# A change to a kernel

A Trainium2 kernel in raw Bass. Each change is traced through the code before it is run; then its result is given, and at the end why.

## The inputs

The reference program's inputs, by name, type and shape:

~~~text
L0_attn_x: float32 [32, 256, 128]
L0_attn_W_in: float32 [512, 128]
L0_attn_conv_w: float32 [256, 1, 4]
L0_attn_conv_b: float32 [256]
L0_attn_W_x: float32 [288, 256]
L0_attn_W_dt: float32 [256, 256]
L0_attn_b_dt: float32 [256]
L0_attn_A_log: float32 [256, 16]
L0_attn_D: float32 [256]
L0_attn_W_out: float32 [128, 256]
L0_ffn_w_gate: float32 [128, 8]
L0_ffn_w1: float32 [8, 128, 256]
L0_ffn_w3: float32 [8, 128, 256]
L0_ffn_w2: float32 [8, 256, 128]
~~~

## The kernel

This version passes the check below. Parts that the changes do not touch are left out, as marked.

~~~python
import concourse.bass as bass
from concourse import mybir
from contextlib import ExitStack
F32 = mybir.dt.float32
F32R = mybir.dt.float32r
I32 = mybir.dt.int32
U32 = mybir.dt.uint32
ALU = mybir.AluOpType
ACT = mybir.ActivationFunctionType
AX_X = mybir.AxisListType.X
P = 128
BATCH, SEQ, D = 32, 256, 128
TOKENS = BATCH * SEQ
TILES = TOKENS // P
GROUP = 512
GROUPS = TOKENS // GROUP
GT = GROUP // P
SPG = GROUP // SEQ
INNER, STATE, TAPS = 256, 16, 4
HALVES = INNER // P
# ... lines 21 to 24 left out
FULL = PAIRS // SLOTS - 1
MIXED = EXPERTS // 2
MOE_TILES = FULL + MIXED + 1
# ... lines 28 to 38 left out
STEPS_A = 12
EXP_CAP = 40.0
SLOT3 = 3
REGION = TOKENS + SLOTS
CHUNKS = ((0, 1), (1, 3))
# ... lines 44 to 49 left out
STORED = (STEPS_A - 2) // 2
SUMS = ((6, 7), (0, 1, 2, 3, 4, 5))
EARLY = (6, 7)
# ... lines 53 to 60 stand in the diff
    yt_dram = nc.dram_tensor("moe_out", (PAIRS, D), F32, kind="Internal").ap()
    ctx = ExitStack()
    with ctx:
        def sb(name, shape, dt=F32):
            return ctx.enter_context(nc.sbuf_tensor(name, shape, dt))
        def pb(name):
            return ctx.enter_context(nc.psum_tensor(name, [P, 2 * GROUP], F32))
        def sem(name):
            return ctx.enter_context(nc.semaphore(name))
        xacc = sb("xacc", [P, TILES, D])
        xnT = sb("xnT", [P, TOKENS])
        xn = sb("xn", [P, TILES * ROW])
# ... lines 73 to 79 stand in the diff
        bdt = sb("bdt", [P, HALVES])
        dsk = sb("dsk", [P, HALVES])
        dsk8 = sb("dsk8", [P, HALVES])
        wg = sb("wg", [P, EXPERTS])
        ident = sb("ident", [P, P])
# ... lines 85 to 87 left out
        dst_u = sb("dst_u", [P, MOE_TILES, GT], U32)
# ... lines 89 to 98 left out
        acc = sb("acc", [P, HALVES, GROUP])
        xc = sb("xc", [P, SLOT3, HALVES, GROUP])
        sz = sb("sz", [P, SLOT3, HALVES, GROUP])
        ebuf = sb("ebuf", [P, HALVES, GROUP])
        th = sb("th", [P, HALVES, GROUP])
        al = sb("al", [P, HALVES, GROUP])
        gbuf = sb("gbuf", [P, HALVES, GROUP])
# ... lines 106 to 112 stand in the diff
        wlox = sb("wlox", [P, 2 * HID], F32R)
        xhi = sb("xhi", [P, 2, SLOTS], F32R)
# ... lines 115 to 126 left out
        def flat(t):
            return t.rearrange("p a b -> p (a b)")
# ... lines 129 to 153 left out
        row_f = flat(al[:, :, :])[:, 960:960 + ENTRIES]
        pad_f = flat(al[:, :, :])[:, 1008:1016]
        st = flat(gbuf[:, :, :])[:, 0:QT * 6].rearrange("p (j s) -> p j s", s=6)
        mv = flat(gbuf[:, :, :])[:, 128:256].rearrange("p (q j s) -> p q j s", q=QUARTERS, s=2)
        var = flat(gbuf[:, :, :])[:, 256:320].rearrange("p (q j) -> p q j", q=QUARTERS)
        rst = flat(gbuf[:, :, :])[:, 320:384].rearrange("p (q j) -> p q j", q=QUARTERS)
        lnv = flat(gbuf[:, :, :])[:, 384:448].rearrange("p (q j) -> p q j", q=QUARTERS)
        nrt = flat(gbuf[:, :, :])[:, 448:448 + QT]
        rstd = sb("rstd", [P, QUARTERS, QT])
        shift = sb("shift", [P, QUARTERS, QT])
        def je(t):
# ... lines 165 to 171 stand in the diff
        inc = je(sz[:, 2, 1, :])
        m1 = gbuf[:, 1, 0:64]
# ... lines 174 to 177 left out
        cmp_m = flat(xc[:, 2, :, :])[:, 0:EXPERTS * STEPS_T].rearrange("p (e m) -> p e m", e=EXPERTS)
        cmp_t = flat(xc[:, 2, :, :])[:, 256:256 + ENTRIES * BINS].rearrange("p (t e) -> p t e", e=BINS)
        cmp_s = flat(y2[:, :, :])[:, 0:ENTRIES * BINS].rearrange("p (t e) -> p t e", e=BINS)
        tail = flat(xc[:, 2, :, :])[:, 896:896 + ENTRIES]
        at_t = flat(xc[:, 2, :, :])[:, 936:936 + ENTRIES]
        odd = flat(xc[:, 2, :, :])[:, 976:976 + ENTRIES]
        PA, PB, PC, PD = pb("PA"), pb("PB"), pb("PC"), pb("PD")
# ... lines 185 to 190 left out
        s_cst = sem("s_cst")
# ... lines 192 to 211 left out
        s_slot = sem("s_slot")
        s_eid = sem("s_eid")
        s_tab = sem("s_tab")
        s_scat = sem("s_scat")
        s_xr = sem("s_xr")
# ... lines 217 to 222 stand in the diff
        s_sz = sem("s_sz")
        s_u = sem("s_u")
        s_g = sem("s_g")
        s_abs = sem("s_abs")
        s_exp = sem("s_exp")
        s_ln = sem("s_ln")
        s_dt = sem("s_dt")
# ... lines 230 to 236 stand in the diff
        s_add = sem("s_add")
        s_w13 = [sem(f"s_w13_{b}") for b in range(2)]
# ... lines 239 to 255 left out
        s_yc = sem("s_yc")
# ... lines 257 to 304 left out
        def _(sp):
# ... lines 306 to 319 left out
            sp.dma_start(cw[:, :, :], conv_w.rearrange("(c p) o k -> p c (o k)", p=P)).then_inc(s_wld, 16)
            sp.dma_start(cb[:, :], conv_b.rearrange("(c p) -> p c", p=P)).then_inc(s_wld, 16)
# ... lines 322 to 370 left out
            for e in range(EXPERTS):
                row = entry(pad_i, e, EXPERTS * REGION - SLOTS)
                sp.dma_start(xs_dram[bass.ds(row, SLOTS), :].rearrange("(j p) d -> p j d", p=P),
                             zrow[:, :, :].broadcast_to([P, GT, ROW])).then_inc(s_fill, 16)
# ... lines 375 to 381 left out
            sp.wait_ge(s_xp, 12)
# ... lines 383 to 409 left out
            held = {t + 2: load_up_last(t + 2, t % 2)}
# ... lines 411 to 415 left out
            for k in STORES:
                sp.wait_ge(s_got[k], 16 * TOP_K)
                sp.wait_ge(s_add, 2 * k + 3)
                at = slice(k * BLOCK, (k + 1) * BLOCK)
# ... lines 420 to 426 left out
        @block.gpsimd
        def _(gp):
# ... lines 429 to 434 stand in the diff
            gp.iota(iot[:, 0:STEPS_T], [[SUB, STEPS_T]], base=0, channel_multiplier=0).then_inc(s_cst, 1)
            gp.iota(iot[:, 128:128 + EXPERTS], [[-1, EXPERTS]], base=EXPERTS, channel_multiplier=0).then_inc(s_cst, 1)
            gp.iota(iot[:, 256:256 + FULL], [[2, FULL]], base=0, channel_multiplier=0).then_inc(s_cst, 1)
            gp.iota(iot[:, 256 + FULL:256 + ENTRIES], [[1, 2 * MIXED + 1]], base=0, channel_multiplier=0).then_inc(s_cst, 1)
            gp.iota(iot[:, 320:320 + EXPERTS], [[REGION, EXPERTS]], base=0, channel_multiplier=0).then_inc(s_cst, 1)
            gp.iota(iot[:, 136:136 + STORED * BLOCK], [[TOP_K * P * BLOCK, STORED], [P, BLOCK]], base=0,
                    channel_multiplier=1).then_inc(s_cst, 1)
# ... lines 442 to 448 stand in the diff
                             base=0, pattern=[[-1, P]], channel_multiplier=1).then_inc(s_cst, 1)
            gp.tensor_copy(thr, iot[:, 0:STEPS_T]).then_inc(s_con, 1)
# ... lines 451 to 466 left out
            for g in ROWS_P:
                normalise(g)
                if g == 6:
                    gp.wait_ge(s_wld, 16 * 10)
                    for k in range(TAPS):
                        gp.tensor_scalar(tap_raw[:, k, :], win_raw[:, 0, :], cw[:, 0, k:k + 1], None, ALU.mult).then_inc(s_tapw, 1)
            def follow(i):
                if 21 <= i < 32:
                    gp.wait_ge(s_dve, TABLES_AT - 2 + 2 * (i - 21))
                elif 32 <= i < 34:
                    gp.wait_ge(s_cv, 3)
                elif i == 34:
                    gp.wait_ge(s_cv, 4)
                elif i == 35:
                    gp.wait_ge(s_taps, 2)
                elif 36 <= i < 38:
                    gp.wait_ge(s_dt, 1)
                elif i == 38:
                    gp.wait_ge(s_cv, 5)
                elif i >= 39:
                    gp.wait_ge(s_ch, min(1 + (i - 39) * CHAIN // 9, (STEPS_A - 2) * CHAIN))
            for n, (q0, qn) in enumerate(CHUNKS):
                gp.wait_ge(s_slot, n + 1)
# ... lines 490 to 499 left out
            for t in range(MOE_TILES):
                gp.wait_ge(s_dst, t + 1)
                gp.wait_ge(s_yc, t + 1)
                for j in range(slots(t) // P):
                    if j == 1:
                        gp.wait_ge(s_h1, min(t + 3, MOE_TILES))
                    elif j == 2:
                        gp.wait_ge(s_h3, min(t + 3, MOE_TILES))
                    elif j == 3:
                        gp.wait_ge(s_T, min(t + 4, MOE_TILES))
                    gp.indirect_dma_start(yt_dram, bass.IndirectOffsetOnAxis(ap=dst_u[:, t, j:j + 1], axis=0),
                                          yo[t % OUTS][:, j, :], None, bounds_check=PAIRS - 1, oob_is_err=False).then_inc(s_ys[t % OUTS], 16)
            for b in range(OUTS):
                gp.wait_ge(s_ys[b], 16 * sum(slots(t) // P for t in range(b, MOE_TILES, OUTS)))
# ... lines 514 to 527 left out
        def _(pe):
            def setup(r):
# ... lines 530 to 537 left out
                elif r == 3:
                    pe.wait_ge(s_wcp, 2)
                    pe.wait_ge(s_tapw, TAPS)
                    for k in range(TAPS):
                        last = pe.transpose(PB[:, k * P:(k + 1) * P], tap_raw[:, k, :], ident[:, :])
                elif r == 1:
                    pe.wait_ge(s_wcp, 3)
                    for ib in range(2):
                        pe.transpose(PB[:, ib * P:(ib + 1) * P], wo_raw[:, ib * P:(ib + 1) * P], ident[:, :])
                    for n, rows in enumerate((wxB, wxC)):
                        for ib in range(2):
                            at = 512 + (n * 2 + ib) * P
                            last = pe.matmul(PB[:, at:at + P], rows[:, ib * P:(ib + 1) * P], inv16, start=True, stop=True)
                else:
                    pe.wait_ge(s_wcp, 5)
                    for ib in range(2):
                        for kb in range(2):
# ... lines 555 to 561 stand in the diff
                q = g * GT // QT
                if q >= 2:
                    pe.wait_ge(s_lcp, q - 1)
                for j in range(GT * g, GT * g + GT):
                    at = logits_at(q) + (j - q * QT) * EXPERTS
                    last = pe.matmul(PC[:, at:at + P], xnT[:, j * P:(j + 1) * P],
                                     wg[:, :].unsqueeze(1).broadcast_to([P, P // EXPERTS, EXPERTS]),
                                     start=True, stop=True)
                last.then_inc(s_lg, 1)
            def ranks(n):
                q0, qn = CHUNKS[n]
                pe.wait_ge(s_msk, choices(n))
                m = msk[:, q0 * QT:(q0 + qn) * QT, :].rearrange("p j e -> p (j e)")
                at, to = q0 * QT * EXPERTS, (q0 + qn) * QT * EXPERTS
                pe.matmul(PD[:, at:to], tri, m, start=True, stop=True).then_inc(s_rk, 1)
                pe.matmul(PD[:, 512 + at:512 + to], ones_pp, m, start=True, stop=True).then_inc(s_rk, 1)
# ... lines 578 to 591 stand in the diff
                if b:
                    pe.wait_ge(s_sz, g + 1)
                else:
                    pe.wait_ge(s_add, g - 1)
                for j in range(GT):
                    for k in range(HALVES):
                        last = pe.matmul(PB[:, j * D:(j + 1) * D], y2[:, k, j * P:(j + 1) * P], WoT[:, k, :],
                                         start=(k == 0), stop=(k == 1))
                last.then_inc(s_out, 1)
            def project(g, slot, b):
                static = isinstance(g, int)
                pe.wait_ge(s_xc, g + 1)
                if not (static and g < 1):
# ... lines 605 to 607 left out
                for c_ in range(HALVES):
                    for k in range(HALVES):
                        last = pe.matmul(PC[:, c_ * GROUP:(c_ + 1) * GROUP], Wc[:, k, c_ * P:(c_ + 1) * P],
                                         xc[:, slot, k, :], start=(k == 0), stop=(k == 1))
                last.then_inc(s_u, 1)
            def source(g, at=0, n=GROUP):
                return xnT[:, bass.ds(g * GROUP + (GROUP + at), n)] if not isinstance(g, int) else \
# ... lines 615 to 623 stand in the diff
                for c_ in range(HALVES):
                    last = pe.matmul(PB[:, c_ * GROUP:(c_ + 1) * GROUP],
                                     WinT[:, INNER + c_ * P:INNER + (c_ + 1) * P], source(g), start=True, stop=True)
                last.then_inc(s_z, 1)
            def mix(g, slot, a, b, c, d):
                static = isinstance(g, int)
# ... lines 630 to 640 stand in the diff
                    if not (static and g + 1 < 1):
                        pe.wait_ge(s_sz, g + 1)
                    if d:
# ... lines 644 to 651 stand in the diff
                    pe.wait_ge(s_xnp, ROWS_P.index(g) + 1)
                elif g in ROWS_V:
# ... lines 654 to 658 left out
                for j in range(GT):
                    t = g * GT + j
                    at = (g % 2) * 512 + j * P
                    last = pe.transpose(PA[:, at:at + P], xn_row[:, t, 0:D], ident[:, :])
# ... lines 663 to 690 left out
            def transp(t, n, b, first):
# ... lines 692 to 695 left out
                for j in range(slots(t) // P):
                    last = pe.transpose(PD[:, j * P:(j + 1) * P], xs[b][:, j, 0:D], ident[:, :])
                last.then_inc(s_T, 1)
            def up(t, b, first):
                pe.wait_ge(s_wlo, t + 1)
                pe.wait_ge(s_xhi, t + 1)
                for m, (ps, free, done) in enumerate(((PA, s_sil, s_h1), (PB, s_hid, s_h3))):
                    if not first:
# ... lines 704 to 709 stand in the diff
                    out_c = [ps[:, c_ * SLOTS:(c_ + 1) * SLOTS] for c_ in range(HALVES)]
                    w_c = [slice(m * HID + c_ * P, m * HID + (c_ + 1) * P) for c_ in range(HALVES)]
# ... lines 712 to 737 left out
            def down(t, n, b, first):
# ... lines 739 to 743 left out
                if not first:
                    pe.wait_ge(s_yc, t)
                for j in range(slots(t) // P):
                    for k in range(HALVES):
                        last = pe.matmul(PD[:, 512 + j * D:512 + (j + 1) * D],
                                         hid[b][:, k * SLOTS + j * P:k * SLOTS + (j + 1) * P],
# ... lines 750 to 756 stand in the diff
            up(1, 1, False)
            transp(2, 1, 0, False)
# ... lines 759 to 766 left out
            for t in range(2 + (FULL - 4) // 2 * 2, MOE_TILES):
# ... lines 768 to 771 left out
                if t + 1 < MOE_TILES:
                    transp(t + 1, (t + 1) // 2, (t + 1) % 2, False)
                down(t - 1, (t - 1) // 2, (t - 1) % 2, False)
            pe.wait_ge(s_sil, MOE_TILES)
            convolved(STEPS_A)
            t = MOE_TILES - 1
            down(t, t // 2, t % 2, False)
# ... lines 779 to 787 stand in the diff
                pe.wait_ge(s_y2, GROUPS + h)
                for j in range(2 * h, 2 * h + 2):
                    at = h * GROUP + j * D
                    for k in range(HALVES):
                        last = pe.matmul(PB[:, at:at + D], y2[:, k, j * P:(j + 1) * P], WoT[:, k, :],
# ... lines 793 to 795 left out
        def _(act):
            act.preload_act_table_set("natural_log_exp_and_others")
            def setup(r):
                act.wait_ge(s_wtp, (0, 3, 1, 2).index(r) + 1)
                if r == 0:
                    act.activation(WinT[:, :], PB[:, 0:512], ACT.Copy).then_inc(s_wcp, 1)
                    act.activation(wdtT, PB[:, 512:1024].rearrange("p (a b) -> p a b", a=2), ACT.Copy).then_inc(s_wcp, 1)
                elif r == 3:
                    act.activation(Wtap[:, :, :], PB[:, 0:512].rearrange("p (a b) -> p a b", a=TAPS),
                                   ACT.Copy).then_inc(s_wcp, 1)
# ... lines 806 to 812 stand in the diff
                                   ACT.Copy).then_inc(s_wcp, 1)
                    act.activation(dsk8[:, :], dsk[:, :], ACT.Copy, scale=-8.0).then_inc(s_wcp, 1)
                    act.activation(nbdt[:, :], bdt[:, :], ACT.Copy, scale=-1.0).then_inc(s_wcp, 1)
                    act.activation(bdt05[:, :], bdt[:, :], ACT.Copy, scale=0.05).then_inc(s_wcp, 1)
            def softmax_exp(n):
                q0, qn = CHUNKS[n]
                J = slice(q0 * QT, (q0 + qn) * QT)
                act.wait_ge(s_dlt, choices(n))
                act.activation(den[:, J], dlt[:, J], ACT.Exp).then_inc(s_edl, 1)
            def normalise(g):
                q = g * GT // QT
                act.wait_ge(s_shift, q + 1)
                for t in range(g * GT, (g + 1) * GT):
                    at = slice(t - q * QT, t - q * QT + 1)
                    last = act.activation(xn_row[:, t, 0:D], xacc[:, t, :], ACT.Identity,
                                          bias=shift[:, q, at], scale=rstd[:, q, at])
                last.then_inc(s_xna, 1)
            def root(q):
# ... lines 831 to 833 left out
                act.activation(rst[:, q], lnv[:, q], ACT.Exp, scale=-0.5).then_inc(s_std, 1)
            def take(g):
                act.wait_ge(s_xt, g + 1)
                act.activation(xnT[:, g * GROUP:(g + 1) * GROUP], PA[:, (g % 2) * 512:(g % 2) * 512 + 512],
                               ACT.Copy).then_inc(s_xnT, 1)
# ... lines 839 to 865 left out
            take(13)
            normalise(15)
# ... lines 868 to 885 stand in the diff
                static = isinstance(g, int)
                nxt = (slot + 1) % SLOT3
                def conv():
                    act.wait_ge(s_xr, g + 2)
# ... lines 890 to 902 stand in the diff
                        act.wait_ge(s_ch, g * CHAIN - 2 * CHAIN + 1)
                    for c_ in range(HALVES):
                        last = act.activation(th[:, c_, :], ebuf[:, c_, :], ACT.Tanh, scale=0.05,
                                              bias=bdt05[:, c_:c_ + 1])
                    last.then_inc(s_th, 1)
                    act.wait_ge(s_th, g)
                    if not (static and g < 2):
                        act.wait_ge(s_ch, g * CHAIN - 2 * CHAIN + SCANNED)
                    act.activation(al[:, :, :], th[:, :, :], ACT.Relu, bias=room[:, :], scale=-0.5).then_inc(s_room, 1)
                    act.wait_ge(s_room, g)
                    act.activation(al[:, :, :], al[:, :, :], ACT.Copy, bias=0.99, scale=-1.0).then_inc(s_al, 1)
# ... lines 914 to 919 left out
                if b:
# ... lines 921 to 924 left out
                    for c_ in range(HALVES):
                        last = act.activation(ebuf[:, c_, :], PC[:, c_ * GROUP:(c_ + 1) * GROUP], ACT.Abs,
                                              bias=bdt[:, c_:c_ + 1])
                    last.then_inc(s_abs, 1)
                    act.wait_ge(s_abs, g + 1)
                    act.activation(ebuf[:, :, :], ebuf[:, :, :], ACT.Exp, scale=-1.0).then_inc(s_exp, 1)
                    act.wait_ge(s_exp, g + 1)
                    act.activation(ebuf[:, :, :], ebuf[:, :, :], ACT.Ln, bias=1.0).then_inc(s_ln, 1)
                    act.preload_act_table_set("silu_and_others")
# ... lines 934 to 947 stand in the diff
            def round_w(t, n, b, first):
                act.wait_ge(s_w13[b], n * 32 + 32)
                if not first:
                    act.wait_ge(s_h3, t - 1)
                act.activation(whi[:, b, :], w13[b], ACT.Copy).then_inc(s_whi, 1)
            def round_mixed(t, b):
# ... lines 954 to 957 left out
                act.activation(whix[:, :], w13x[m], ACT.Copy).then_inc(s_whix, 1)
# ... lines 959 to 969 left out
            def round_x(t, b):
                act.wait_ge(s_T, t + 1)
                act.activation(xhi[:, b, 0:slots(t)], PD[:, 0:slots(t)], ACT.Copy).then_inc(s_xhi, 1)
            def gate(t, first):
# ... lines 974 to 976 left out
                act.activation(halves(sil, t), halves(PA[:, :], t), ACT.Silu).then_inc(s_sil, 1)
            def tile_step(t, n, b, more):
# ... lines 979 to 981 left out
                if more and isinstance(t, int) and is_mixed(t + 1):
# ... lines 983 to 985 left out
            held = STEPS_A - 1
            mix(held, held % SLOT3, True, True, True, True, True)
            round_w(0, 0, 0, True)
            round_x(0, 0)
            act.wait_ge(s_z, held + 2)
# ... lines 991 to 998 stand in the diff
            gate(1, False)
            round_x(2, 0)
# ... lines 1001 to 1016 left out
        def _(ve):
            count = [0]
            def link(ins):
                count[0] += 1
                ins.then_inc(s_dve, 1)
                ve.wait_ge(s_dve, count[0])
            ve.sem_inc(s_add, 1)
            def spread(q, j0, j1):
                if j0 == 0:
                    ve.wait_ge(s_x[q] if q else s_x0, 16)
                for j in range(j0, j1):
                    if q == 0 and j == QT // 2:
                        ve.wait_ge(s_x[q], 16)
                    last = ve.bn_stats(st[:, j, :], xacc[:, q * QT + j, :])
                link(last)
            def variance(q):
# ... lines 1033 to 1035 left out
                ve.tensor_scalar(var[:, q], mv[:, q, :, 1], EPS, None, ALU.add).then_inc(s_var, 1)
                ve.wait_ge(s_var, q + 1)
            def factors(q):
# ... lines 1039 to 1042 left out
                ve.scalar_tensor_tensor(shift[:, q], mv[:, q, :, 0], -1.0, rstd[:, q],
                                        ALU.mult, ALU.mult).then_inc(s_shift, 1)
            def scale(g):
# ... lines 1046 to 1059 left out
            def take_logits(q):
                ve.wait_ge(s_lg, (q + 1) * QT // GT)
                at, Q = logits_at(q), slice(q * QT, (q + 1) * QT)
                ve.tensor_copy(L[:, Q, :], je(PC[:, at:at + QT * EXPERTS])).then_inc(s_lcp, 1)
# ... lines 1064 to 1066 left out
            def choose(n):
# ... lines 1068 to 1074 left out
                ve.tensor_tensor(msk[:, J, :], oh1[:, J, :], oh2[:, J, :], ALU.add).then_inc(s_msk, 1)
                ve.tensor_tensor(dlt[:, J], m2[:, J], m1[:, J], ALU.subtract).then_inc(s_dlt, 1)
            def place(n):
# ... lines 1078 to 1086 left out
                link(ve.tensor_tensor(tmp[:, J, :], tmp[:, J, :], je(PD[:, 0:512])[:, J, :], ALU.add))
                link(ve.tensor_tensor(tmp[:, J, :], tmp[:, J, :], reg0.unsqueeze(1).broadcast_to(shape), ALU.add))
                for k, oh in enumerate((oh1, oh2)):
                    link(ve.tensor_tensor(L2[:, J, :], oh[:, J, :], tmp[:, J, :], ALU.mult))
                    link(ve.reduce_sum(sf[:, k, J], L2[:, J, :], AX_X))
                ve.wait_ge(s_edl, n + 1)
                link(ve.tensor_scalar(c1[:, J], den[:, J], 1.0, None, ALU.add))
                link(ve.reciprocal(xn_row[:, J, SHARE], c1[:, J]))
                link(ve.tensor_tensor(xn_row[:, J, SHARE + 1], xn_row[:, J, SHARE], den[:, J], ALU.mult))
# ... lines 1096 to 1102 stand in the diff
                    ve.wait_ge(s_ch, g * CHAIN - CHAIN + n)
                if part == 0:
                    ve.wait_ge(s_th, g)
                    step(ve.scalar_tensor_tensor(gbuf[:, :, :], th[:, :, :], -1.0, xc[:, prv], ALU.add, ALU.mult))
                elif part == 1:
# ... lines 1108 to 1114 stand in the diff
                    after(3)
                    for c_ in range(HALVES):
                        last = ve.tensor_tensor_scan(hbuf[:, c_, :], al[:, c_, :], gbuf[:, c_, :], 0.0, ALU.mult, ALU.add)
                    step(last)
                elif part == 3:
                    after(4)
                    step(ve.scalar_tensor_tensor(hbuf[:, :, :], gates[:, 1:2, :].broadcast_to([P, HALVES, GROUP]), 1.0,
                                                 hbuf[:, :, :], ALU.add, ALU.mult))
                else:
# ... lines 1124 to 1130 left out
                    if part == 4:
                        ve.tensor_tensor(y2[:, :, :], hbuf[:, :, :], sz[:, prv], ALU.mult).then_inc(s_y2, 1)
                    else:
                        for h in range(2):
                            at = slice(h * SEQ, (h + 1) * SEQ)
                            ve.tensor_tensor(y2[:, :, at], hbuf[:, :, at], sz[:, prv, :, at], ALU.mult).then_inc(s_y2, 1)
            def softplus(g):
                ve.wait_ge(s_ln, g + 1)
                for c_ in range(HALVES):
# ... lines 1140 to 1158 stand in the diff
                if static and (g - 2) // 2 in EARLY:
                    ve.wait_ge(s_got[(g - 2) // 2], 16 * TOP_K)
                at = bass.ds(g * GT - 2 * GT, GT) if not static else slice((g - 2) * GT, (g - 1) * GT)
                ve.tensor_tensor(xacc[:, at, :], PB[:, 0:GROUP].rearrange("p (j d) -> p j d", j=GT),
# ... lines 1163 to 1197 stand in the diff
            factors(0)
            spread(1, 0, QT)
            variance(1)
            spread(2, 0, H)
            factors(1)
            spread(2, H, QT)
            variance(2)
            spread(3, 0, QT)
# ... lines 1206 to 1257 left out
            ve.tensor_scalar(tile_r[:, :], eid_f, -1.0, float(EXPERTS), ALU.mult, ALU.add).then_inc(s_tab, 1)
            mixer(ve, mix, 0, 1)
            ve.wait_ge(s_tab, 1)
            ve.wait_ge(s_slot, len(CHUNKS))
# ... lines 1262 to 1264 left out
            def low(t, b, first):
# ... lines 1266 to 1268 left out
                ve.tensor_tensor(xlo[:, b, 0:slots(t)], PD[:, 0:slots(t)], xhi[:, b, 0:slots(t)].bitcast(F32), ALU.subtract).then_inc(s_xlo, 1)
            def glu(t, b, first):
# ... lines 1271 to 1274 left out
                ve.tensor_tensor(halves(hid[b], t), halves(sil, t), halves(PB[:, :], t), ALU.mult).then_inc(s_hid, 1)
# ... lines 1276 to 1306 left out
            def share(t, b, first):
# ... lines 1308 to 1311 left out
                ve.tensor_tensor(part[:, 0:n, :], mine[:, 0:n, :], xs[b][:, 0:n, SHARE:SHARE + TOP_K],
                                 ALU.mult).then_inc(s_part, 1)
                ve.scalar_tensor_tensor(dst_u[:, tile_at(t), 0:n], mine[:, 0:n, 1].unsqueeze(1), float(P * BLOCK),
                                        xs[b][:, 0:n, HOME].unsqueeze(1), ALU.mult, ALU.add).then_inc(s_dst, 1)
            def sum_p(t, b, first):
                ve.wait_ge(s_part, t + 1)
                if not first:
                    ve.wait_ge(s_yc, t - 1)
                n = slots(t) // P
                ve.reduce_sum(slot_p[:, b, 0:n], part[:, 0:n, :], AX_X).then_inc(s_ps, 1)
            def scale_y(t, b, ring, used):
# ... lines 1323 to 1327 left out
                ve.tensor_tensor(yo[ring][:, 0:n, :], PD[:, 512:512 + n * D].rearrange("p (j d) -> p j d", j=n),
                                 slot_p[:, b, 0:n].unsqueeze(2).broadcast_to([P, n, D]), ALU.mult).then_inc(s_yc, 1)
# ... lines 1330 to 1350 left out
            held = STEPS_A - 1
# ... lines 1352 to 1359 left out
            turns = (MOE_TILES - 1 - opening) // OUTS
# ... lines 1361 to 1367 left out
            for t in range(opening + turns * OUTS, MOE_TILES):
                static_step_v(t)
# ... lines 1370 to 1405 stand in the diff
            for part_ in range(3):
                chain(g, slot, part_)
# ... lines 1408 to 1413 stand in the diff
            for part_ in range(3):
                chain(g, slot, part_)
# ... lines 1416 to 1418 left out
            for h in range(2):
                ve.wait_ge(s_out, GROUPS + 1 + h)
                ve.wait_ge(s_got[BLOCKS - 1], 16 * TOP_K)
                at = slice(TILES - GT + 2 * h, TILES - GT + 2 * h + 2)
                ve.tensor_tensor(xacc[:, at, :], PB[:, h * (GROUP + 2 * D):h * (GROUP + 2 * D) + 2 * D].rearrange("p (j d) -> p j d", j=2),
                                 xacc[:, at, :], ALU.add).then_inc(s_add, 1)
# ... lines 1425 to 1445 left out
~~~

## The check

Each version is built for the chip and then run in the instruction-level simulator with its race detector on. The run must end, and the outputs must be finite and agree with the reference within bounds. A version can fail by a data race, a semaphore race, a deadlock, NaN or inf, wrong values, a read of memory that it has not written, or a refusal by the build. The simulator fills memory that was never written with NaN and refuses most reads of bytes that still belong to an earlier tile. The race detector takes semaphore waits and drains, with what follows from them, as order. Queue order serves between TensorE's matmuls and transposes, except in the row-tile case below; on another engine it does not order a compute instruction's write after an earlier compute instruction's read, whatever the distance. It also counts as data races, when nothing orders them, two engines on one PSUM bank and 32-partition quadrant, reads included; two matmuls from different row tiles of one tiling mode into one bank and quadrant; and two Pool instructions in which different Q7 cores both read or both write the same 16 partitions, the cores being counted from each operand's start partition. A wait on an engine's compute instruction covers its earlier compute instructions. Most reads of SBUF or PSUM bytes last written under another tensor's name are refused, padding included.

## Change 1, to the kernel above

~~~diff
--- before.py
+++ after.py
@@ -53,8 +53,11 @@
 STORES = (5, 6)
 OUTS = 8
 CHAIN = 6
+B_USED, C_USED = 3, 5
 SCANNED = 4
 TABLES_AT = 78
+STRIP = 32
+STRIPS = P // STRIP
 def block_kernel(nc, x, W_in, conv_w, conv_b, W_x, W_dt, b_dt, A_log, D_skip, W_out,
                  w_gate, w1, w3, w2, out):
     xs_dram = nc.dram_tensor("moe_in", (EXPERTS * REGION, ROW), F32, kind="Internal").ap()
@@ -73,7 +76,7 @@
         xn_row = xn[:, :].rearrange("p (t r) -> p t r", r=ROW)
         WinT = sb("WinT", [P, 2 * INNER])
         Wc = sb("Wc", [P, HALVES, INNER])
-        WgB = sb("WgB", [P, 4, P])
+        WgS = sb("WgS", [P, HALVES, STRIP])
         WoT = sb("WoT", [P, HALVES, D])
         cw = sb("cw", [P, HALVES, TAPS])
         cb = sb("cb", [P, HALVES])
@@ -106,7 +109,9 @@
         hbuf = sb("hbuf", [P, HALVES, GROUP])
         Wtap = sb("Wtap", [P, TAPS, P])
         y2 = sb("y2", [P, HALVES, GROUP])
-        thg = sb("thg", [P, SLOT3, 2, GROUP])
+        held_g = sb("held_g", [P, 2, GROUP])
+        lgt = sb("lgt", [P, P])
+        tg = sb("tg", [P, STRIPS, 2])
         whi = sb("whi", [P, 2, 2 * HID], F32R)
         wlo = sb("wlo", [P, 2, 2 * HID], F32R)
         whix = sb("whix", [P, 2 * HID], F32R)
@@ -165,7 +170,7 @@
             return t.rearrange("p (j e) -> p j e", e=EXPERTS)
         L = je(hbuf[:, 0, :])
         L2 = je(hbuf[:, 1, :])
-        oh1, oh2 = je(thg[:, 2, 0, :]), je(thg[:, 2, 1, :])
+        oh1, oh2 = je(held_g[:, 0, :]), je(held_g[:, 1, :])
         msk = je(y2[:, 0, :])
         tmp = je(y2[:, 1, :])
         tot = je(sz[:, 2, 0, :])
@@ -217,6 +222,7 @@
         s_xp = sem("s_xp")
         s_z = sem("s_z")
         s_tap0 = sem("s_tap0")
+        s_c0 = sem("s_c0")
         s_taps = sem("s_taps")
         s_cv = sem("s_cv")
         s_xc = sem("s_xc")
@@ -230,7 +236,10 @@
         s_th = sem("s_th")
         s_al = sem("s_al")
         s_room = sem("s_room")
-        s_thg = sem("s_thg")
+        s_lt = sem("s_lt")
+        s_tg = sem("s_tg")
+        s_gb = sem("s_gb")
+        s_hold = sem("s_hold")
         s_ch = sem("s_ch")
         s_y2 = sem("s_y2")
         s_out = sem("s_out")
@@ -429,6 +438,7 @@
             gp.memset(ident[:, :], 0.0).then_inc(s_cst, 1)
             gp.memset(tri, 0.0).then_inc(s_cst, 1)
             gp.memset(room[:, :], 0.99 - 0.5).then_inc(s_cst, 1)
+            gp.memset(WgS[:, :, :], 0.0).then_inc(s_cst, 1)
             gp.memset(ones_pp, 1.0).then_inc(s_cst, 1)
             gp.memset(inv16, 1.0 / STATE).then_inc(s_cst, 1)
             gp.memset(ones64, 1.0).then_inc(s_cst, 1)
@@ -442,7 +452,7 @@
             gp.iota(iot[:, 136 + STORED * BLOCK:136 + TILES], [[TOP_K * P * BLOCK, BLOCKS - STORED], [1, BLOCK]],
                     base=STORED * TOP_K * P * BLOCK, channel_multiplier=BLOCK).then_inc(s_cst, 1)
             gp.iota(iot[:, 200:201], [[0, 1]], base=PAIRS, channel_multiplier=1).then_inc(s_cst, 1)
-            gp.wait_ge(s_cst, 14)
+            gp.wait_ge(s_cst, 15)
             gp.affine_select(out=ident[:, :], in_=ident[:, :], compare_op=ALU.not_equal, fill=1.0,
                              base=0, pattern=[[-1, P]], channel_multiplier=1).then_inc(s_cst, 1)
             gp.affine_select(out=tri, in_=tri, compare_op=ALU.is_ge, fill=1.0,
@@ -555,7 +565,7 @@
                             last = pe.matmul(PB[:, ib * 256:(ib + 1) * 256], wx_raw[:, kb, ib * P:(ib + 1) * P],
                                              wdtT[:, kb, :], start=(kb == 0), stop=(kb == 1))
                 last.then_inc(s_wtp, 1)
-            pe.wait_ge(s_cst, 16)
+            pe.wait_ge(s_cst, 17)
             pe.wait_ge(s_wg, 16)
             def logits(g):
                 pe.wait_ge(s_xnT, g + 1)
@@ -578,14 +588,25 @@
             def gates(g, slot, b):
                 static = isinstance(g, int)
                 if not (static and g < 1):
-                    pe.wait_ge(s_thg, g)
+                    pe.wait_ge(s_ch, g * CHAIN - CHAIN + B_USED)
+                    if static and g == STEPS_A - 1:
+                        pe.wait_ge(s_hold, 1)
                 else:
                     pe.wait_ge(s_slot, len(CHUNKS))
+                for k in range(HALVES):
+                    for j in range(STRIPS):
+                        last = pe.matmul(PD[j * STRIP:(j + 1) * STRIP, 0:P], WgS[:, k, :],
+                                         xc[:, slot, k, j * P:(j + 1) * P], start=(k == 0), stop=(k == 1))
+                last.then_inc(s_g, 1)
+            def spread(g):
+                pe.wait_ge(s_tg, g)
+                if not (isinstance(g, int) and g < 2):
+                    pe.wait_ge(s_ch, g * CHAIN - 2 * CHAIN + C_USED)
                 for n in range(2):
-                    for k in range(HALVES):
-                        last = pe.matmul(PD[:, n * GROUP:(n + 1) * GROUP], WgB[:, n * 2 + k, :],
-                                         xc[:, slot, k, :], start=(k == 0), stop=(k == 1))
-                last.then_inc(s_g, 1)
+                    rows_n = PD[:, n * GROUP:(n + 1) * GROUP].rearrange("p (j b c) -> p b j c", j=STRIPS, b=STRIPS)
+                    for b in range(STRIPS):
+                        last = pe.transpose(rows_n[:, b], tg[:, b, n:n + 1].broadcast_to([P, P]), ident[:, :])
+                last.then_inc(s_gb, 1)
             def out(g, slot, b):
                 static = isinstance(g, int)
                 pe.wait_ge(s_y2, g - 1)
@@ -615,9 +636,10 @@
                     xnT[:, (g + 1) * GROUP + at:(g + 1) * GROUP + at + n]
             def convolved(g):
                 pe.matmul(PA[:, GROUP:2 * GROUP], WinT[:, P:2 * P], source(g), start=True, stop=True).then_inc(s_xr, 1)
-                pe.matmul(PA[:, SEQ:GROUP], WinT[:, 0:P], source(g, SEQ, SEQ), start=True, stop=True)
+                both = PA[:, 0:GROUP].rearrange("p (s l) -> p s l", s=SPG)
+                src = source(g).rearrange("p (s l) -> p s l", s=SPG)
                 for j in range(TAPS):
-                    last = pe.matmul(PA[:, j:SEQ], Wtap[:, TAPS - 1 - j, :], source(g, 0, SEQ - j),
+                    last = pe.matmul(both[:, :, j:SEQ], Wtap[:, TAPS - 1 - j, :], src[:, :, 0:SEQ - j],
                                      start=(j == 0), stop=(j == TAPS - 1))
                 last.then_inc(s_xp, 1)
             def gated(g):
@@ -630,11 +652,15 @@
                 if a and not (static and g == STEPS_A):
                     if not (static and g + 1 < 1):
                         pe.wait_ge(s_taps, g + 1)
-                    if static and g == 0:
-                        pe.wait_ge(s_xc, 1)
+                    pe.wait_ge(s_c0, g + 1)
                     convolved(g)
+                if c and not (static and g == STEPS_A):
+                    spread(g)
                 if d:
                     out(g, slot, b)
+                if c and static and g == STEPS_A:
+                    pe.wait_ge(s_yc, MOE_TILES)
+                    spread(g)
                 if b:
                     project(g, slot, b)
                 if a:
@@ -644,8 +670,6 @@
                         pe.wait_ge(s_add, g)
                     gated(g)
                 if b:
-                    if static and g == STEPS_A:
-                        pe.wait_ge(s_yc, MOE_TILES)
                     gates(g, slot, b)
             def rows(g, between=None):
                 if g in ROWS_P:
@@ -704,6 +728,7 @@
                         pe.wait_ge(free, t)
                     elif m == 0:
                         pe.wait_ge(s_taps, STEPS_A + 1)
+                        pe.wait_ge(s_c0, STEPS_A + 1)
                     else:
                         pe.wait_ge(s_sz, STEPS_A + 1)
                         pe.wait_ge(s_add, STEPS_A - 1)
@@ -750,7 +775,8 @@
                                          (w2x[t - FULL] if mixed and j >= GT // 2 else w2b[b])[:, k * D:(k + 1) * D],
                                          start=(k == 0), stop=(k == 1))
                 last.then_inc(s_y, 1)
-            pe.wait_ge(s_thg, STEPS_A)
+            pe.wait_ge(s_lt, STEPS_A)
+            pe.wait_ge(s_hold, 1)
             transp(0, 0, 0, True)
             up(0, 0, True)
             transp(1, 0, 1, False)
@@ -779,9 +805,11 @@
             pe.wait_ge(s_hid, MOE_TILES)
             mixer(pe, mix, STEPS_A, GROUPS - 1)
             g = GROUPS - 1
+            spread(g)
             project(g, g % SLOT3, True)
             out(g, g % SLOT3, True)
             gates(g, g % SLOT3, True)
+            spread(g + 1)
             out(g + 1, (g + 1) % SLOT3, False)
             pe.wait_ge(s_add, GROUPS)
             for h in range(2):
@@ -806,7 +834,7 @@
                 elif r == 1:
                     act.activation(WoT[:, :, :], PB[:, 0:256].rearrange("p (a b) -> p a b", a=2), ACT.Copy,
                                    scale=-0.125).then_inc(s_wcp, 1)
-                    act.activation(WgB[:, :, :], PB[:, 512:1024].rearrange("p (a b) -> p a b", a=4),
+                    act.activation(WgS[:, :, 0:2], PB[:, 512:1024].rearrange("p (n k b) -> p k n b", n=2, k=HALVES)[:, :, :, 0],
                                    ACT.Copy).then_inc(s_wcp, 1)
                 else:
                     act.activation(Wc[:, :, :], PB[:, 0:512].rearrange("p (a b) -> p a b", a=2),
@@ -868,18 +896,16 @@
             take(14)
             take(15)
             act.wait_ge(s_xr, 1)
-            act.activation(acc[:, 1, :], PA[:, GROUP:2 * GROUP], ACT.Identity, bias=cb[:, 1:2], scale=cw[:, 1, TAPS - 1:TAPS])
-            act.wait_ge(s_xp, 1)
-            act.activation(acc[:, 0, SEQ:GROUP], PA[:, SEQ:GROUP], ACT.Identity,
-                           bias=cb[:, 0:1], scale=cw[:, 0, TAPS - 1:TAPS]).then_inc(s_tap0, 1)
+            act.activation(acc[:, 1, :], PA[:, GROUP:2 * GROUP], ACT.Identity, bias=cb[:, 1:2],
+                           scale=cw[:, 1, TAPS - 1:TAPS]).then_inc(s_tap0, 1)
             setup(1)
             softmax_exp(1)
             act.preload_act_table_set("silu_and_others")
             setup(2)
+            act.wait_ge(s_xp, 1)
+            act.activation(xc[:, 0, 0, :], PA[:, 0:GROUP], ACT.Silu, bias=cb[:, 0:1]).then_inc(s_c0, 1)
             act.wait_ge(s_taps, 1)
-            act.activation(xc[:, 0, 0, 0:SEQ], PA[:, 0:SEQ], ACT.Silu, bias=cb[:, 0:1])
-            act.activation(xc[:, 0].rearrange("p a b -> p (a b)")[:, SEQ:2 * GROUP], flat(acc[:, :, :])[:, SEQ:2 * GROUP],
-                           ACT.Silu).then_inc(s_xc, 1)
+            act.activation(xc[:, 0, 1, :], acc[:, 1, :], ACT.Silu).then_inc(s_xc, 1)
             act.wait_ge(s_z, 1)
             act.activation(sz[:, 0].rearrange("p a b -> p (a b)"), PB[:, :], ACT.Silu).then_inc(s_sz, 1)
             def mix(g, slot, a, b, c, d, held=False):
@@ -890,13 +916,11 @@
                     if not (static and g + 1 < 1):
                         act.wait_ge(s_xc, g + 1)
                     act.activation(acc[:, 1, :], PA[:, GROUP:2 * GROUP], ACT.Identity,
-                                   bias=cb[:, 1:2], scale=cw[:, 1, TAPS - 1:TAPS])
+                                   bias=cb[:, 1:2], scale=cw[:, 1, TAPS - 1:TAPS]).then_inc(s_tap0, 1)
                     act.wait_ge(s_xp, g + 2)
                     if not (static and g < 2):
                         act.wait_ge(s_ch, g * CHAIN - CHAIN)
-                    act.activation(xc[:, nxt, 0, 0:SEQ], PA[:, 0:SEQ], ACT.Silu, bias=cb[:, 0:1])
-                    act.activation(acc[:, 0, SEQ:GROUP], PA[:, SEQ:GROUP], ACT.Identity,
-                                   bias=cb[:, 0:1], scale=cw[:, 0, TAPS - 1:TAPS]).then_inc(s_tap0, 1)
+                    act.activation(xc[:, nxt, 0, :], PA[:, 0:GROUP], ACT.Silu, bias=cb[:, 0:1]).then_inc(s_c0, 1)
                 def decay():
                     act.wait_ge(s_dt, g)
                     if not (static and g < 2):
@@ -934,14 +958,18 @@
                 if a and not held:
                     act.wait_ge(s_z, g + 2)
                     act.activation(sz[:, nxt].rearrange("p a b -> p (a b)"), PB[:, :], ACT.Silu).then_inc(s_sz, 1)
-                if b:
-                    act.wait_ge(s_g, g + 1)
-                    act.activation(thg[:, slot].rearrange("p a b -> p (a b)"), PD[:, :], ACT.Tanh,
-                                   scale=0.5).then_inc(s_thg, 1)
                 if a and not held:
                     act.wait_ge(s_taps, g + 2)
-                    act.activation(xc[:, nxt].rearrange("p a b -> p (a b)")[:, SEQ:2 * GROUP], flat(acc[:, :, :])[:, SEQ:2 * GROUP],
-                                   ACT.Silu).then_inc(s_xc, 1)
+                    act.activation(xc[:, nxt, 1, :], acc[:, 1, :], ACT.Silu).then_inc(s_xc, 1)
+                if b:
+                    if held:
+                        act.wait_ge(s_gb, g)
+                        act.activation(held_g[:, :, :], PD[:, :].rearrange("p (n l) -> p n l", n=2), ACT.Copy).then_inc(s_hold, 1)
+                    act.wait_ge(s_lt, g + 1)
+                    if not (static and g < 1):
+                        act.wait_ge(s_gb, g)
+                    act.activation(tg[:, :, :], lgt[:, :].rearrange("p (b n) -> p b n", b=STRIPS)[:, :, 0:2], ACT.Tanh,
+                                   scale=0.5).then_inc(s_tg, 1)
             mixer(act, mix, 0, 1)
             act.wait_ge(s_tab, 1)
             mixer(act, mix, 1, STEPS_A - 1)
@@ -991,8 +1019,7 @@
             act.activation(sz[:, STEPS_A % SLOT3].rearrange("p a b -> p (a b)"), PB[:, :], ACT.Silu).then_inc(s_sz, 1)
             round_w(1, 0, 1, True)
             act.wait_ge(s_taps, held + 2)
-            act.activation(xc[:, STEPS_A % SLOT3].rearrange("p a b -> p (a b)")[:, SEQ:2 * GROUP], flat(acc[:, :, :])[:, SEQ:2 * GROUP],
-                           ACT.Silu).then_inc(s_xc, 1)
+            act.activation(xc[:, STEPS_A % SLOT3, 1, :], acc[:, 1, :], ACT.Silu).then_inc(s_xc, 1)
             gate(0, True)
             round_x(1, 1)
             round_w(2, 1, 0, False)
@@ -1096,7 +1123,8 @@
                 ve.tensor_copy(slot_u[:, :, J], sf[:, :, J]).then_inc(s_slot, 1)
             def chain(g, slot, part):
                 prv = (slot + 2) % SLOT3
-                gates = thg[:, prv]
+                kept = isinstance(g, int) and g == STEPS_A - 1
+                gates = held_g if kept else PD[:, :].rearrange("p (n l) -> p n l", n=2)
                 def step(ins):
                     ins.then_inc(s_ch, 1)
                 def after(n):
@@ -1108,7 +1136,10 @@
                     after(1)
                     ve.wait_ge(s_al, g)
                     step(ve.memset(al[:, :, :].rearrange("p a (s l) -> p a s l", s=SPG)[:, :, :, 0], 0.0))
-                    ve.wait_ge(s_thg, g)
+                    if kept:
+                        ve.wait_ge(s_hold, 1)
+                    else:
+                        ve.wait_ge(s_gb, g)
                     step(ve.scalar_tensor_tensor(gbuf[:, :, :], gates[:, 0:1, :].broadcast_to([P, HALVES, GROUP]), 1.0,
                                                  gbuf[:, :, :], ALU.add, ALU.mult))
                 elif part == 2:
@@ -1140,19 +1171,20 @@
                     last = ve.scalar_tensor_tensor(ebuf[:, c_, :], PC[:, c_ * GROUP:(c_ + 1) * GROUP],
                                                    nbdt[:, c_:c_ + 1], ebuf[:, c_, :], ALU.max, ALU.add)
                 last.then_inc(s_dt, 1)
-            def tap(g, j, c_):
-                if c_ == 0:
-                    if j == 1:
-                        ve.wait_ge(s_tap0, g + 2)
-                    else:
-                        ve.wait_ge(s_cv, g * 2 + j + 1)
-                own = slice(1 - c_, SPG)
-                a_v = acc[:, c_, :].rearrange("p (s l) -> p s l", s=SPG)[:, own, j:SEQ]
-                p_v = PA[:, c_ * GROUP:(c_ + 1) * GROUP].rearrange("p (s l) -> p s l", s=SPG)[:, own]
-                ins = ve.scalar_tensor_tensor(a_v, p_v[:, :, 0:SEQ - j], cw[:, c_, TAPS - 1 - j:TAPS - j],
-                                              a_v, ALU.mult, ALU.add)
-                if c_ == HALVES - 1:
-                    ins.then_inc(s_taps if j == TAPS - 1 else s_cv, 1)
+            def turn(g):
+                ve.wait_ge(s_g, g + 1)
+                if not (isinstance(g, int) and g < 1):
+                    ve.wait_ge(s_tg, g)
+                ve.transpose(lgt[:, :], PD[:, 0:P]).then_inc(s_lt, 1)
+            def tap(g, j):
+                if j == 1:
+                    ve.wait_ge(s_tap0, g + 2)
+                else:
+                    ve.wait_ge(s_cv, g * 2 + j + 1)
+                a_v = acc[:, 1, :].rearrange("p (s l) -> p s l", s=SPG)[:, :, j:SEQ]
+                p_v = PA[:, GROUP:2 * GROUP].rearrange("p (s l) -> p s l", s=SPG)
+                ve.scalar_tensor_tensor(a_v, p_v[:, :, 0:SEQ - j], cw[:, 1, TAPS - 1 - j:TAPS - j],
+                                        a_v, ALU.mult, ALU.add).then_inc(s_taps if j == TAPS - 1 else s_cv, 1)
             def add_out(g):
                 static = isinstance(g, int)
                 ve.wait_ge(s_out, g)
@@ -1163,35 +1195,34 @@
                                  xacc[:, at, :], ALU.add).then_inc(s_add, 1)
             def mix(g, slot, a, b, c, d):
                 if a:
-                    tap(g, 1, 0)
-                    tap(g, 1, 1)
+                    tap(g, 1)
                 if d:
                     add_out(g)
                 if c:
                     chain(g, slot, 0)
                 if a:
-                    tap(g, 2, 0)
-                    tap(g, 2, 1)
+                    tap(g, 2)
                 if c:
                     chain(g, slot, 1)
                 if a:
-                    tap(g, 3, 0)
-                    tap(g, 3, 1)
+                    tap(g, 3)
                 if c:
                     chain(g, slot, 2)
                     chain(g, slot, 3)
+                if b:
+                    turn(g)
+                if c:
                     chain(g, slot, 4)
                 if b:
                     softplus(g)
             def mix_before_experts(g, slot, a, b, c, d):
-                tap(g, 1, 0)
-                tap(g, 1, 1)
+                tap(g, 1)
                 add_out(g)
                 chain(g, slot, 0)
                 for j in (2, 3):
-                    tap(g, j, 0)
-                    tap(g, j, 1)
+                    tap(g, j)
                 softplus(g)
+                turn(g)
             H = QT // 2
             spread(0, 0, QT)
             variance(0)
@@ -1370,36 +1401,32 @@
             g = STEPS_A
             slot = g % SLOT3
             chain(g, slot, 0)
-            tap(g, 1, 0)
-            tap(g, 1, 1)
+            tap(g, 1)
             t = MOE_TILES - 1
             scale_y(t, t % 2, t % OUTS, t // OUTS)
             add_out(g)
-            tap(g, 2, 0)
-            tap(g, 2, 1)
+            tap(g, 2)
             chain(g, slot, 1)
-            tap(g, 3, 0)
-            tap(g, 3, 1)
+            tap(g, 3)
             chain(g, slot, 2)
             chain(g, slot, 3)
+            turn(g)
             chain(g, slot, 4)
             softplus(g)
             for g in range(STEPS_A + 1, GROUPS - 2):
                 mix(g, g % SLOT3, True, True, True, True)
             g = GROUPS - 2
             slot = g % SLOT3
-            tap(g, 1, 0)
-            tap(g, 1, 1)
+            tap(g, 1)
             add_out(g)
             chain(g, slot, 0)
-            tap(g, 2, 0)
-            tap(g, 2, 1)
+            tap(g, 2)
             chain(g, slot, 1)
-            tap(g, 3, 0)
-            tap(g, 3, 1)
+            tap(g, 3)
             chain(g, slot, 2)
             softplus(g)
             chain(g, slot, 3)
+            turn(g)
             chain(g, slot, 4)
             g = GROUPS - 1
             slot = g % SLOT3
@@ -1408,6 +1435,7 @@
             softplus(g)
             chain(g, slot, 3)
             add_out(g)
+            turn(g)
             chain(g, slot, 4)
             g = GROUPS
             slot = g % SLOT3
~~~

### Trace

1. The hunks in order.
 - Constants: `B_USED, C_USED = 3, 5`; `STRIP`, `STRIPS` = 32, 4.
 - SBUF: `WgB` becomes `WgS` [P,2,32]; `thg` becomes `held_g`, `lgt`, `tg`; `oh1`/`oh2` move onto `held_g`.
 - Semaphores: `s_c0`, `s_lt`, `s_tg`, `s_gb`, `s_hold` are added, `s_thg` goes.
 - Pool: one more memset; the `s_cst` counts 14/16 become 15/17.
 - TensorE: `gates` writes four 32-partition strips in PD bank 0; a new `spread` writes both PD banks; `convolved` covers both sequences in PA bank 0; `mix`, `up` and the tail are rewired.
 - ScalarE: `WgS` fill, `s_c0` Silu, `held_g` copy, Tanh into `tg`.
 - VectorE: `chain` reads PD or `held_g`; `turn` is new; `tap` covers half 1 only; `mix`, `mix_before_experts` and the tail are reordered.

2. Constant count. The memsets shown were 6 (ident, tri, room, ones_pp, inv16, ones64) and the iotas 8, giving 14. One memset makes 15, and two selects make 17. ScalarE writes `WgS[:, :, 0:2]` after `s_wtp`, which follows TensorE's `pe.wait_ge(s_cst, 17)` provided the left-out setup calls come after that line. The zero columns 2 to 31 are written under the name `WgS`. TensorE's `setup(2)` waits `s_wcp` at 5 (2+1+2), so `WgS` is complete before `gates`. Space shrinks.

3. Is the gate layout right? Strip j of `gates` puts gate n of token j*128+i at partition 32j+n, column i. A VectorE transpose works on 32x32 blocks, as the Trainium skill's Vector page states, so `lgt[32j+r, 32b+n]` is gate n of token j*128+32b+r. The Tanh keeps it as `tg[32j+r, b, n]`. A transpose of that column broadcast to 128 gives every partition a row indexed 32j+r, and `rows_n[:, b]` stores it at j*128+b*32+r. The token order is restored.

4. Accumulation. In `gates` k is outer and j inner. Each k=0 start clears its own quadrant of bank 0, as the PSUM page of the Trainium skill gives the zero region, so strip 1's start leaves strip 0 alone. All four strips use all 128 rows, so no row tiles differ. In `spread` nothing accumulates. The step-0 stationary operand of the transpose is not ruled on by the Trainium skill; the builder's view of it is not visible.

5. Convolution. `convolved(g)` overwrites PA only after `s_taps` and `s_c0` reach g+1: for g=0 that is one each, from the initial taps and the initial Silu. `tap(g, 2)` waits `s_cv` at 2g+3; with two increments per step from g=-1, the g=0 value is 3, which `tap(0, 1)` gives. `tap(g, 3)` waits 2g+4. `acc[:, 1]` is rewritten after `s_xc` g+1, whose Silu read it. `xc[:, nxt, 0]` is rewritten after chain(g-1) ends, at `g * CHAIN - CHAIN`. For g=1, slot 2 held tables, and `act.wait_ge(s_tab, 1)` stands before that step. The earlier write of `xc[:, 0, 0]` no longer waits for `s_taps`; whether an alias lives there is in lines left out.

6. Steady-state PD order, g=5. The base of chain(5) in `s_ch` is 24, since `after(n)` waits `g * CHAIN - CHAIN + n`. Its six steps are gbuf (25), memset (26), gate B (27), scan (28), gate C (29) and y2 (30). `spread(5)` waits `s_tg` 5 and `s_ch` 23, chain(4)'s use of C. `gates(5)` waits 27, chain(5)'s use of B, and writes bank 0 only. Bank 1 keeps C until 29. `turn(5)` reads bank 0 after `s_g` 6, and `spread(6)` waits `s_tg` 6, which follows `s_lt` 6. No bank is shared without order.

7. Does that loop close in time at g=5? VectorE issues chain parts 0 to 3 (to 29), then `turn(5)`. TensorE's 27 is reached before the turn, so `gates(5)` runs and `s_g` reaches 6. ScalarE produces `s_th` and `s_al` before its own wait on `s_lt` 6. No cycle there.

8. The first step differs harmlessly: `gates(0)` waits `s_slot` instead, so the rank reads of PD are over.

9. The last step before the experts is 11 (`held = STEPS_A - 1`). There VectorE's order is `mix_before_experts`, whose printed body is `tap(g, 1)`, `add_out(g)`, `chain(g, slot, 0)`, taps 2 and 3, `softplus(g)`, `turn(g)`. Only part 0 of chain(11) is in it. Chains 1 to 10 leave `s_ch` at 60, which `follow` confirms with its cap `(STEPS_A - 2) * CHAIN`. Part 0 makes it 61.
 Can `gates(11)` pass? It runs `pe.wait_ge(s_ch, g * CHAIN - CHAIN + B_USED)`, which is 66-6+3 = 63, and only then `pe.wait_ge(s_hold, 1)`. The hold wait is added to the chain wait and does not replace it. The missing 62 and 63 come from part 1 of chain(11).

10. Could part 1 run before the turn? Its steps go out on VectorE after part 0, and part 0 is issued inside the body whose last call is `turn(11)`. The printed body has no part 1 between them, so it can only follow. `turn(11)` waits `s_g` 12, whose twelfth increment is the last matmul of `gates(11)`. So TensorE waits for VectorE's part 1, and VectorE stands at `ve.wait_ge(s_g, g + 1)` in front of part 1. Is there another source of `s_ch`? Only `step` inside `chain` increments it in the printed code, and `after(1)` fits a base of zero. The call site of `mix_before_experts` is left out, but its own body already holds both ends.

11. Does the rest of step 11 rescue it? ScalarE's `act.wait_ge(s_gb, g)` wants 11, met by `spread(11)`, and the copy raises `s_hold` to 1. It then waits `s_lt` 12 and stops. TensorE's later `pe.wait_ge(s_lt, STEPS_A)` also needs turn(11), so the turn cannot be meant for after the experts. Nothing breaks the cycle.

12. Remaining places. At g=12, TensorE defers `spread(12)` behind `s_yc` MOE_TILES, and `scale_y` of the last tile precedes chain part 1 on VectorE: no cycle. In the tail, `gates(15)` waits B of chain(15), issued before `turn(15)`, and `spread(16)` follows `s_tg` 16. `up` waits both PA readers.

13. Weighing. The cycle at step 11 is certain on every schedule: 63 is wanted, 61 is reached, and the two missing increments stand behind the wait it feeds. The unseen alias of `xc[:, 0, 0]` and the legality of the step-0 stationary operand are only possible faults. The forecast is a deadlock between TensorE and VectorE just before the experts.

Verdict before the run: it deadlocks (chance of passing: 5 in 100).

### Result

The version deadlocked.

~~~text
DeadlockException: Deadlock detected!
simulate(): machine quiescent with 5 timeline(s) still parked — deadlock:
  Core 0: DVE waits for PE, PE waits for DVE.
  The program has branches, so an instruction said to be still to come may never run.
  Core 0: DVE is stuck at I-4699 (EventSemaphore, just before kernel.py:1178): s_g (Sem144) is 11 and must be >= 12. PE I-2525 (Matmult, kernel.py:598) would add 1, but comes 8 instructions after I-2517, where PE is stuck; 4 more instructions would add to it.
  Core 0: PE is stuck at I-2517 (EventSemaphore, just before kernel.py:598): s_ch (Sem156) is 61 and must be >= 63. DVE I-4714 (Memset, kernel.py:1138) would add 1, but comes 9 instructions after I-4699, where DVE is stuck; 34 more instructions would add to it.
  Core 0: ACT is stuck at I-3600 (EventSemaphore, just before kernel.py:971): s_lt (Sem152) is 11 and must be >= 12. DVE I-4700 (StreamTranspose, kernel.py:1178) would add 1, but comes 1 instruction after I-4699, where DVE is stuck; 4 more instructions would add to it.
  Core 0: SP is stuck at I-264 (EventSemaphore, just before kernel.py:341): s_whi (Sem182) is 0 and must be >= 1. ACT I-3603 (Activation, kernel.py:980) would add 1, but comes 2 instructions after I-3600, where ACT is stuck; 19 more instructions would add to it.
  Core 0: PL is stuck at I-1349 (EventSemaphore, just before kernel.py:520): s_dst (Sem198) is 0 and must be >= 1. DVE I-4705 (TensorScalarPtr, kernel.py:1345) would add 1, but comes 4 instructions after I-4699, where DVE is stuck; 27 more instructions would add to it.
~~~

## Trying a fix

Step 9 found it and step 10 closed the circle: PE's wait at 63 for `s_ch`, standing at 61, holds back the twelfth `s_g` for which DVE waits. `held_g` serves chain(11), so only the `s_hold` wait belongs in `gates(11)`.

~~~diff
--- before.py
+++ after.py
@@ -589,7 +589,8 @@
                 static = isinstance(g, int)
                 if not (static and g < 1):
-                    pe.wait_ge(s_ch, g * CHAIN - CHAIN + B_USED)
                     if static and g == STEPS_A - 1:
                         pe.wait_ge(s_hold, 1)
+                    else:
+                        pe.wait_ge(s_ch, g * CHAIN - CHAIN + B_USED)
                 else:
                     pe.wait_ge(s_slot, len(CHUNKS))
~~~

`spread(11)` already waits for 59 on `s_ch` and for `s_tg` 11, which cover chain(10)'s and `turn(10)`'s reads of PD. ScalarE then copies PD and raises `s_hold`, so `gates(11)` can overwrite bank 0 and `turn(11)` runs. `spread(12)` wants 65, which chain(11) supplies. The later waits balance. What remains is a race that the deadlock may have hidden, likely one resting on left-out aliases such as that of `xc[:, 0, 0]`. Chance of passing: 77 in 100.

The patched version passed the check.

The run confirms that the wait at g = 11 was the fault and the check found no race behind it; the patched version was not run on a chip. The patch cures the circle: `gates(11)` now waits only for the copy that frees PD, group 0 keeps its `s_slot` wait, and every other group keeps its `s_ch` wait. It gives up no part of the change. The forecast's doubt about `xc[:, 0, 0]` was, as it said, a guess at left-out aliases, and the check found nothing there.

## Why change 1 failed

The deciding rule is in the code: an engine's later increment cannot pass its own earlier wait. Before the change, `gates(g)` waited for `s_thg`, which ScalarE's Tanh raised after reading PD, so `gates(11)` needed no step of chain(11), and postponing chain(11) did no harm. The Trainium skill's hang page lists unsatisfiable semaphore waits as a cause of hangs, so a chip would hang too (not run).

The trace in hindsight. The forecast was right, and steps 9 and 10 decided it. Step 11's stop of ScalarE at `s_lt` 12 is also in the message.

Step 6 has one false label: the `y2` product raises `s_y2`, not `s_ch`, so the sixth `s_ch` step (30) is not y2 and likely stands in the left-out lines of `chain`'s last branch. No count that the forecast rests on changes.

Step 4's doubt about the step-0 broadcast operand is settled for the builder and simulator, since the patched version keeps that line and passes; a chip was not run. The alias doubt on `xc[:, 0, 0]` in step 5 is settled for the check in the same way. Steps 2, 5, 7, 10 and 12 leaned partly on left-out lines: the setup calls, the table aliases, ScalarE's full order, the call site of `mix_before_experts`, and parts of the tail.

To carry over. When a buffer reuse is guarded by a count from a consumer chain and one step saves a copy and postpones that chain, check that the copy's semaphore replaces the count there, and that the increments awaited are not issued behind a wait on the guarded instruction's own result.
